# A change to a kernel

A Trainium2 kernel in raw Bass. Each change is traced through the code before it is run; then its result is given, and at the end why.

## The inputs

From the reference program:

~~~python
kernel_name = 'mk_conv_preact_d1_conv_nchw64_12e633'
~~~

The reference program's inputs, by name, type and shape:

~~~text
x: float32 [16, 64, 192, 192]
L0_conv_w1: float32 [8, 16]
L0_conv_b1: float32 [8]
L0_conv_w2: float32 [144, 8]
L0_conv_b2: float32 [144]
L0_conv_lk_filter: float32 [16, 16, 13, 13]
L0_conv_fusion_w: float32 [64, 64]
L0_conv_fusion_b: float32 [64]
~~~

## The kernel

This version passes the check below. Parts that the changes do not touch are left out, as marked.

~~~python
from contextlib import ExitStack
import concourse.bass as bass
from concourse import mybir
F32 = mybir.dt.float32
F16 = mybir.dt.float16
ALU = mybir.AluOpType
ACT = mybir.ActivationFunctionType
AX = mybir.AxisListType
B, C, H, W = 16, 64, 192, 192
ATT = 16
IDT = C - ATT
HID = 8
LK, SK = 13, 3
PH, PW = 4, 2
NQ = H // PH
BY, BM = 4, 4
T = 12
TS = T // 2
P4 = NQ // T
P8 = 2 * P4
NW = W // 4
MW = NW + 1
PIX = P4 * 2 * W
HALF = 2 * W
R = 16
ZROWS = NQ + 1
ZS = 64.0
WS = 1024.0
WF = 48.0
TINY = 1e-30
MID = [(by, m) for by in (1, 2) for m in (0, 1)]
BLOCKS = MID + [(by, m) for by in range(BY) for m in range(-1, BM - 1) if (by, m) not in MID]
NM, NB = len(MID), len(BLOCKS)
NS = NB - NM
NPOS = PH * PW
NT = SK * SK
GN_EPS = 1e-5
EDGE = 6
CHAIN = 32
SCALES_AT = 11
_C = {}
# ... lines 42 to 46 left out
NCONST = _at
def build(nc, x, wbase, consts, tap, out):
    with ExitStack() as ctx:
        def sb(name, shape, dt=F32):
            return ctx.enter_context(nc.sbuf_tensor(name, shape, dt))
        def ps(name, shape):
            return ctx.enter_context(nc.psum_tensor(name, shape, F32))
        def sem(name):
            return ctx.enter_context(nc.semaphore(name))
# ... lines 56 to 124 left out
        same_ready = sem("same_ready")
        conv_done = [sem(f"conv_done{k}") for k in range(3)]
# ... lines 127 to 135 left out
        b_copied = sem("b_copied")
        ab_ready = sem("ab_ready")
        even_ready = sem("even_ready")
        odd_ready = sem("odd_ready")
# ... lines 140 to 142 left out
        z_ready = sem("z_ready")
# ... lines 144 to 153 left out
        mid_ready = sem("mid_ready")
# ... lines 155 to 158 left out
        def c(name):
            a, n = _C[name]
            return cst[:, a:a + n]
        def mid(e):
            n = NM * NPOS
            return m_sum[:, :] if e == 2 else w_mid[:, e * n:(e + 1) * n, :].rearrange("p n m -> p (n m)")
        def same(e):
            return (s_sum if e == 2 else s_base[:, e:e + 1, :]).rearrange("p s n -> p (s n)")
# ... lines 167 to 171 left out
        att_v = x.rearrange("b c (p k l) w -> b k l c p w", k=2, l=2)
        def images(eng, image):
            image(eng, 0, 0, True, False)
            with eng.Fori(0, (B - 2) // 2) as i:
                image(eng, 2 * i + 1, 1, False, False)
                image(eng, 2 * i + 2, 0, False, False)
            image(eng, B - 1, (B - 1) % 2, False, True)
        def wait_apart(eng, waited, count):
            eng.wait_ge(waited, count)
            eng.sem_inc(apart, 1)
        def parts_of_x():
# ... lines 183 to 186 left out
        def _(sp):
            def load_x(b, t, slot, landed, before=None):
                if before is not None:
                    wait_apart(sp, landed, before)
                for k, part, ch in parts_of_x():
                    sp.dma_start(xr[part, bass.ds(slot, 1), :].rearrange("c s (p n) -> c (s p) n", p=P4),
                                 x_v[bass.ds(b, 1), k, ch, bass.ds(P4 * t, P4), :].rearrange("b c p n -> (b c) p n")
                                 ).then_inc(landed, 16)
            def store(b, t, slot, m):
                wait_apart(sp, out_ready, m + 1)
                for k, part, ch in parts_of_x():
                    sp.dma_start(out_v[bass.ds(b, 1), k, ch, bass.ds(P4 * t, P4), :].rearrange("b c p n -> (b c) p n"),
                                 xr[part, bass.ds(slot, 1), :].rearrange("c s (p n) -> c (s p) n", p=P4)
                                 ).then_inc(x_store, 16)
                wait_apart(sp, x_store, 64 * (m + 1))
            base_v = wbase.rearrange("p (e k) -> p e k", e=2)
            sp.dma_start(m_base[:, :, :, :].rearrange("p e k m -> p e (k m)"), base_v[:, :, 0:NM * 128]).then_inc(base_load, 16)
            sp.dma_start(s_base, base_v[:, :, NM * 128:]).then_inc(base_load, 16)
            for m in range(T):
                load_x(0, m, m, x_first[m % 4], 64 * (m // 4) if m >= 4 else None)
            for k in range(R - T):
                if k == 1:
                    sp.wait_ge(same_ready, 3)
                load_x(1, k, T + k, x_load[k % 2], 64 * (k // 2) if k >= 2 else None)
            with sp.Fori(0, B - 2) as b:
                with sp.Fori(0, 4) as g:
                    for u in range(2):
                        m = b * T + g * 2 + u
                        store(b, g * 2 + u, m % R, m)
                        load_x(b + 1, g * 2 + u + 4, m % R, x_load[u], 64 * (6 * b + g + 2))
                with sp.Fori(0, 2) as g:
                    for u in range(2):
                        m = b * T + 8 + g * 2 + u
                        store(b, 8 + g * 2 + u, m % R, m)
                        load_x(b + 2, g * 2 + u, m % R, x_load[u], 64 * (6 * b + g + 6))
            b = B - 2
            for t in range(8):
                store(b, t, (b * T + t) % R, b * T + t)
                load_x(b + 1, t + 4, (b * T + t) % R, x_load[t % 2], 64 * (6 * b + t // 2 + 2))
            for t in range(8, T):
                store(b, t, (b * T + t) % R, b * T + t)
            with sp.Fori(0, T) as t:
                m = (B - 1) * T + t
                store(B - 1, t, m % R, m)
            sp.wait_ge(x_store, 64 * B * T)
# ... lines 232 to 238 left out
        def z_wide_parts(t):
            return [(q0, n, r0, [(0, 128)] if parts[0] == (0, 64) else parts) for q0, n, r0, parts in z_parts(t)]
        SETUP = 14
        @block.gpsimd
        def _(pool):
            def load_att(b, t, par, s):
                if s is not None:
                    pool.wait_ge(z_norm, s - 1)
                for ix in range(PW):
                    for h in range(2):
                        if isinstance(t, int) and t == 0:
                            p0, n, r0 = 0, 5 + h, 1 - h
                        elif isinstance(t, int) and t == T - 1:
                            p0, n, r0 = 45 + h, 3 - h, 0
                        else:
                            p0, n, r0 = P4 * t + 1 + h, P4, 0
                        at = 64 * ix + 32 * h
                        for l in range(2):
                            pool.dma_start(raw[at + 16 * l:at + 16 * l + 16, par, r0:r0 + n, :],
                                           att_v[bass.ds(b, 1), 1 - h, l, 0:ATT, bass.ds(p0, n), :]
                                           .rearrange("b c p w -> (b c) p w")).then_inc(att_load[par], 16)
            load_att(0, 0, 0, None)
            load_att(0, 1, 1, None)
            pool.wait_ge(setup_chain, SETUP)
            nc.gpsimd.partition_all_reduce(magmax[:, :], mags[:, :], 128, bass.bass_isa.ReduceOp.max).then_inc(setup_max, 1)
            def largest(b):
                wait_apart(pool, prep_dve, CHAIN * b + 19)
                nc.gpsimd.partition_all_reduce(wmax[:, :], kmax[:, :], 128,
                                               bass.bass_isa.ReduceOp.max).then_inc(max_ready, 1)
            def middle_blocks(b):
                wait_apart(pool, prep_dve, CHAIN * b + 21)
                nc.gpsimd.tensor_tensor(w_mid[:, :, :],
                                        vtap[:, :].rearrange("p (n o) -> p n o", o=1).to_broadcast([128, 2 * NM * NPOS, ATT]),
                                        c("delta").rearrange("p (o m) -> p o m", o=1).to_broadcast([128, 2 * NM * NPOS, ATT]),
                                        ALU.mult).then_inc(mid_made, 1)
                pool.wait_ge(mid_made, 3 * b + 1)
                nc.gpsimd.tensor_tensor(w_mid[:, :, :], w_mid[:, :, :],
                                        m_base[:, :, :, :].rearrange("p e k (n m) -> p (e k n) m", m=ATT),
                                        ALU.add).then_inc(mid_made, 1)
                pool.wait_ge(mid_made, 3 * b + 2)
                nc.gpsimd.tensor_tensor(m_sum[:, :], mid(0), mid(1), ALU.add).then_inc(mid_made, 1)
            def image(eng, b, par, first, last):
                with eng.Fori(1, T // 2 - 1) as j:
                    for u in range(2):
                        load_att(b, 2 * j + u, u, b * T + 2 * j + u)
                for t in (T - 2, T - 1):
                    load_att(b, t, t % 2, b * T + t)
                if not last:
                    for t in (0, 1):
                        load_att(b + 1, t, t, (b + 1) * T + t)
                    largest(b + 1)
                    middle_blocks(b + 1)
            largest(0)
            middle_blocks(0)
            images(pool, image)
        @block.scalar
        def _(act):
            act.dma_start(cst[:, :], consts).then_inc(const_load, 16)
            act.dma_start(taps[:, :, :], tap.rearrange("p (n t) -> p n t", t=NT)).then_inc(const_load, 16)
            def evacuate(g, par):
                act.wait_ge(fuse_done, g + 1)
                nc.scalar.activation(fus[:, :, 0:HALF], fus[:, :, 0:HALF], ACT.Identity,
                                     bias=c("fb"), scale=unscale[:, par:par + 1]).then_inc(fused_ready, 1)
            def identity_part(g, par):
                for h in range(P4):
                    if not (isinstance(g, int) and g == 0):
                        act.wait_ge(f_split, P4 * g + h - 3)
                    src = xr[0:96, bass.ds(g % R, 1), h * HALF:(h + 1) * HALF].rearrange("p s n -> p (s n)")
                    nc.scalar.activation(f_z[:, h, :], src, ACT.Identity,
                                         bias=shf[0:96, par, 0:1], scale=scl[0:96, par, 0:1]).then_inc(f_norm, 1)
            def conv_part(g, h, s, e):
                act.wait_ge((even_ready, odd_ready)[e], s + 1)
                if h == 0 and e == 0 and not (isinstance(g, int) and g == 0):
                    act.wait_ge(fuse_done, g - 1)
                y = (y_even, y_odd)[e]
                for j in range(4):
                    last = nc.scalar.activation(place(f_hi[:, h, :], j, e), y[32 * j:32 * j + 32, P4 * h:P4 * h + P4, :], ACT.Copy)
                last.then_inc(f_conv, 1)
            def move_a(s, par):
                act.wait_ge(conv_done[0], s + 1)
                if not (isinstance(s, int) and s == 0):
                    act.wait_ge(f_ready, 2 * s)
                a = conv[:, 0, 0:P8 * MW].rearrange("p (a n) -> p a n", a=P8)
                nc.scalar.activation(y_odd[0:64, :, :], a[64:128, :, 0:NW], ACT.Copy, scale=cscale[64:128, par:par + 1])
                nc.scalar.activation(y_odd[64:128, :, :], a[0:64, :, 1:MW], ACT.Copy,
                                     scale=cscale[0:64, par:par + 1]).then_inc(a_moved, 1)
            def copy_b(s, par):
                act.wait_ge(conv_done[1], s + 1)
                nc.scalar.activation(y_even[:, :, :], conv[:, 1, 0:P8 * NW].rearrange("p (a n) -> p a n", a=P8), ACT.Copy,
                                     scale=cscale[:, par:par + 1]).then_inc(b_copied, 1)
            def z_piece(t, par, ipar, s):
                act.wait_ge(att_load[par], 128 * ((s - par) // 2 + 1) if isinstance(s, int) else (s - par) * 64 + 128)
                if not (isinstance(s, int) and s == 0):
                    act.wait_ge(z_ready, s)
                for q0, n, r0, parts in z_parts(t):
                    for a, b in parts:
                        j0 = 2 if a < 64 else 0
                        last = nc.scalar.activation(z_f[a:b, r0:r0 + n, j0:j0 + W], raw[a:b, par, r0:r0 + n, :], ACT.Identity,
                                                    bias=shf[a:b, ipar, 1:2], scale=scl[a:b, ipar, 1:2])
                last.then_inc(z_norm, 1)
                act.wait_ge(z_norm, s + 1)
                for q0, n, r0, parts in z_wide_parts(t):
                    for a, b in parts:
                        for e in range(2):
                            nc.scalar.activation(z_hi[a:b, e, bass.ds(q0, n), :], z_f[a:b, r0:r0 + n, e:4 * MW:4], ACT.Copy)
                act.wait_ge(z_added, s + 1)
                for q0, n, r0, parts in z_wide_parts(t):
                    for a, b in parts:
                        last = nc.scalar.activation(z_hi[a:b, 2, bass.ds(q0, n), :], z_sum[a:b, r0:r0 + n, :], ACT.Copy)
                last.then_inc(z_high, 1)
            def prep_root(b):
                act.wait_ge(prep_dve, CHAIN * b + 4)
                nc.scalar.activation(root[:, :], vg[:, :], ACT.Sqrt).then_inc(root_ready, 1)
            def prep_hidden(b):
                act.wait_ge(prep_dve, CHAIN * b + 14)
                nc.scalar.activation(hid[:, :], hpre[:, :], ACT.Gelu).then_inc(hid_ready, 1)
            def high_of(b, e, s):
                act.wait_ge(mid_made, 3 * b + (3 if e == 2 else 2))
                if s is not None:
                    act.wait_ge(conv_done[e], s)
                nc.scalar.activation(w_hi[:, e, 0:NM, :].rearrange("p k m -> p (k m)"), mid(e), ACT.Copy,
                                     scale=wscale[:, 0:1]).then_inc(mid_high, 1)
            def high_of_fusion(b, par):
                act.wait_ge(prep_dve, CHAIN * b + CHAIN)
                nc.scalar.activation(a_hi[:, par, :], c("fw"), ACT.Copy, scale=avec[:, 0:1]).then_inc(a_high, 1)
            def image(eng, b, par, first, last):
                def step(t):
                    s = b * TS + t
                    at = t if isinstance(t, int) else None
                    old = 1 - par if at == 0 else par
                    begin = first and at == 0
                    ahead = at == TS - 1 and not last
                    if not begin:
                        conv_part(2 * s - 2, 0, s - 1, 1)
                        conv_part(2 * s - 1, 1, s - 1, 0)
                        conv_part(2 * s - 1, 1, s - 1, 1)
                    if at == 0 and not first:
                        high_of(b, 2, s)
                        high_of_fusion(b, par)
                    if at != TS - 1:
                        z_piece(2 * t + 2, 0, par, 2 * s + 2)
                    if not begin:
                        evacuate(2 * s - 2, old)
                    identity_part(2 * s, par)
                    if ahead:
                        prep_root(b + 1)
                    move_a(s, par)
                    if at != TS - 1:
                        z_piece(2 * t + 3, 1, par, 2 * s + 3)
                    elif not last:
                        act.wait_ge(prep_dve, CHAIN * (b + 1) + SCALES_AT)
                        z_piece(0, 0, 1 - par, 2 * s + 2)
                        z_piece(1, 1, 1 - par, 2 * s + 3)
                        copy_b(s, par)
                        evacuate(2 * s - 1, par)
                        prep_hidden(b + 1)
                    identity_part(2 * s + 1, par)
                    if not begin and not ahead:
                        evacuate(2 * s - 1, old)
                    if not ahead:
                        copy_b(s, par)
                    else:
                        high_of(b + 1, 0, s + 1)
                        high_of(b + 1, 1, s + 1)
                    conv_part(2 * s, 0, s, 0)
                step(0)
                with eng.Fori(1, TS - 2) as t:
                    step(t)
                step(TS - 2)
                step(TS - 1)
            for e in range(3):
                act.wait_ge(setup_chain, SETUP + (7 if e == 2 else 6))
                nc.scalar.activation(w_hi[:, e, NM:NB, :].rearrange("p k m -> p (k m)"), same(e), ACT.Copy,
                                     scale=wscale[:, 0:1]).then_inc(same_high, 1)
            act.wait_ge(zeroed, 9)
            prep_root(0)
            act.wait_ge(prep_dve, SCALES_AT)
            for k in range(2):
                z_piece(k, k, 0, k)
            prep_hidden(0)
            for e in range(3):
                high_of(0, e, None)
            high_of_fusion(0, 0)
            images(act, image)
            steps, lpar = B * TS, (B - 1) % 2
            conv_part(2 * steps - 2, 0, steps - 1, 1)
            conv_part(2 * steps - 1, 1, steps - 1, 0)
            conv_part(2 * steps - 1, 1, steps - 1, 1)
# ... lines 427 to 429 left out
        def _(dve):
            def residual(g):
                dve.wait_ge(fused_ready, g + 1)
                dst = xr[:, bass.ds(g % R, 1), :].rearrange("p s (a n) -> p (s a) n", a=P4)
                nc.vector.tensor_tensor(dst, dst, fus[:, :, 0:HALF], ALU.add).then_inc(out_ready, 1)
            def identity_split(g, k):
                if not (isinstance(g, int) and g < 2):
                    dve.wait_ge(fuse_done, g - 1)
                for h in range(P4 + 1):
                    if h < P4:
                        dve.wait_ge(f_norm, P4 * g + h + 1)
                        nc.vector.tensor_copy(f_hi[0:96, k, h * HALF:(h + 1) * HALF], f_z[:, h, :]).then_inc(f_cast, 1)
                    if h > 0:
                        at = slice((h - 1) * HALF, h * HALF)
                        dve.wait_ge(f_cast, P4 * g + h)
                        nc.vector.tensor_tensor(f_lo[0:96, k, at], f_z[:, h - 1, :], f_hi[0:96, k, at],
                                                ALU.subtract).then_inc(f_split, 1)
            def conv_low(g, h, e):
                dve.wait_ge(f_conv, 2 * g + e + 1)
                y = (y_even, y_odd)[e]
                for j in range(4):
                    last = nc.vector.tensor_tensor(place(f_lo[:, h, :], j, e), y[32 * j:32 * j + 32, P4 * h:P4 * h + P4, :],
                                                   place(f_hi[:, h, :], j, e), ALU.subtract)
                if e == 1:
                    last.then_inc(f_ready, 1)
            def even_columns(s, par):
                dve.wait_ge(a_moved, s + 1)
                dve.wait_ge(b_copied, s + 1)
                nc.vector.tensor_tensor(y_odd[:, :, :], y_odd[:, :, :], y_even[:, :, :], ALU.add).then_inc(ab_ready, 1)
                dve.wait_ge(ab_ready, s + 1)
                a = conv[:, 0, 0:P8 * MW].rearrange("p (a n) -> p a n", a=P8)[:, :, 0:NW]
                nc.vector.scalar_tensor_tensor(out=y_even[:, :, :], in0=a, scalar=cscale[:, par:par + 1], in1=y_even[:, :, :],
                                               op0=ALU.mult, op1=ALU.add).then_inc(even_ready, 1)
            def odd_columns(s, par):
                dve.wait_ge(conv_done[2], s + 1)
                dve.wait_ge(even_ready, s + 1)
                nc.vector.scalar_tensor_tensor(out=y_odd[:, :, :], in0=conv[:, 2, 0:P8 * NW].rearrange("p (a n) -> p a n", a=P8),
                                               scalar=cscale[:, par:par + 1], in1=y_odd[:, :, :],
                                               op0=ALU.mult, op1=ALU.subtract).then_inc(odd_ready, 1)
            def z_split(t, s):
                dve.wait_ge(z_norm, s + 1)
                for q0, n, r0, parts in z_wide_parts(t):
                    for a, b in parts:
                        last = nc.vector.tensor_tensor(z_sum[a:b, r0:r0 + n, :], z_f[a:b, r0:r0 + n, 1:4 * MW:4],
                                                       z_f[a:b, r0:r0 + n, 2:4 * MW:4], ALU.add)
                last.then_inc(z_added, 1)
                dve.wait_ge(z_high, s + 1)
                dve.wait_ge(z_added, s + 1)
                for q0, n, r0, parts in z_wide_parts(t):
                    for a, b in parts:
                        rows = bass.ds(q0, n)
                        for e in range(2):
                            nc.vector.tensor_tensor(z_lo[a:b, e, rows, :], z_f[a:b, r0:r0 + n, e:4 * MW:4],
                                                    z_hi[a:b, e, rows, :], ALU.subtract)
                        last = nc.vector.tensor_tensor(z_lo[a:b, 2, rows, :], z_sum[a:b, r0:r0 + n, :],
                                                       z_hi[a:b, 2, rows, :], ALU.subtract)
                last.then_inc(z_ready, 1)
            def statistics(t, m, landed, count):
                dve.wait_ge(landed, count)
                for n in range(3):
                    nc.vector.bn_stats(stats[:, bass.ds(3 * t + n, 1), :].rearrange("p s n -> p (s n)"),
                                       xr[:, bass.ds(m % R, 1), 512 * n:512 * n + 512].rearrange("p s n -> p (s n)")
                                       ).then_inc(stat_done, 1)
            linked = [0]
            def link_of(b, first):
                linked[0] = first
                def link(ins):
                    ins.then_inc(prep_dve, 1)
                    linked[0] += 1
                    dve.wait_ge(prep_dve, CHAIN * b + linked[0])
                return link
            def prepare_mean(b):
                link = link_of(b, 0)
                wait_apart(dve, stat_done, 3 * T * b + 3 * T)
                link(nc.vector.bn_aggr(st[:, 0:2], stats[:, :, :].rearrange("p s n -> p (s n)")))
            def prepare_variance(b):
                link = link_of(b, 1)
                dve.wait_ge(group_mean, b + 1)
                link(nc.vector.tensor_tensor(st[:, 2:3], st[:, 0:1], small[:, 0:1], ALU.subtract))
                link(nc.vector.scalar_tensor_tensor(out=st[:, 3:4], in0=st[:, 2:3], scalar=st[:, 2:3], in1=st[:, 1:2],
                                                    op0=ALU.mult, op1=ALU.add))
                dve.wait_ge(group_stats, b + 1)
                link(nc.vector.tensor_scalar(vg[:, :], small[:, 7:12:4], GN_EPS, None, ALU.add))
            def prepare_scales(b, par):
                link = link_of(b, 4)
                dve.wait_ge(root_ready, b + 1)
                link(nc.vector.reciprocal(rstd[:, :], root[:, :]))
                link(nc.vector.tensor_tensor(newt[:, :], rstd[:, :], rstd[:, :], ALU.mult))
                link(nc.vector.tensor_tensor(newt[:, :], newt[:, :], vg[:, :], ALU.mult))
                link(nc.vector.tensor_scalar(newt[:, :], newt[:, :], -0.5, 1.5, ALU.mult, ALU.add))
                link(nc.vector.tensor_tensor(rstd[:, :], rstd[:, :], newt[:, :], ALU.mult))
                link(nc.vector.tensor_scalar(scl[:, par, :], rstd[:, :], ZS, None, ALU.mult))
                link(nc.vector.scalar_tensor_tensor(out=shf[:, par, :], in0=small[:, 4:9:4], scalar=-1.0, in1=scl[:, par, :],
                                                    op0=ALU.mult, op1=ALU.mult))
                link(nc.vector.tensor_tensor(pooled[:, :], small[:, 14:15], rstd[:, 1:2], ALU.mult))
                link(nc.vector.tensor_scalar(pw1[:, :], c("w1"), pooled[:, 0:1], None, ALU.mult))
            def prepare_kernel(b):
                link = link_of(b, 13)
                dve.wait_ge(hidden_pre, b + 1)
                link(nc.vector.tensor_tensor(hpre[:, :], small[:, 16:16 + HID], c("b1"), ALU.add))
                dve.wait_ge(hid_ready, b + 1)
                link(nc.vector.tensor_tensor(kprod[:, :, :], c("w2").rearrange("p (t j) -> p t j", j=HID),
                                             hid[:, :].rearrange("p (o j) -> p o j", o=1).to_broadcast([128, NT, HID]), ALU.mult))
                link(nc.vector.tensor_reduce(kern[:, :], kprod[:, :, :], AX.X, ALU.add))
                link(nc.vector.tensor_tensor(kern[:, :], kern[:, :], c("b2"), ALU.add))
                link(nc.vector.tensor_reduce(kmax[:, :], kern[:, :], AX.X, ALU.max, apply_absolute_value=True))
                link(nc.vector.tensor_tensor(kmax[:, :], kmax[:, :], lkmax[:, :], ALU.max))
                link(nc.vector.tensor_tensor(vprod[:, :, :], taps[:, :, :],
                                             kern[:, :].rearrange("p (o t) -> p o t", o=1).to_broadcast([128, 2 * NM * NPOS, NT]),
                                             ALU.mult))
                link(nc.vector.tensor_reduce(vtap[:, :], vprod[:, :, :], AX.X, ALU.add))
            def prepare_results(b, par):
                link = link_of(b, 21)
                dve.wait_ge(max_ready, b + 1)
                link(nc.vector.tensor_scalar(wsafe[:, :], wmax[:, :], TINY, None, ALU.max))
                link(nc.vector.tensor_scalar(avec[:, :], wsafe[:, :], c("rows")[:, 0:1], c("rows")[:, 1:2], ALU.mult, ALU.add))
                link(nc.vector.scalar_tensor_tensor(out=fscale[:, 0:1], in0=wsafe[:, :], scalar=magmax[:, 1:2], in1=magmax[:, 0:1],
                                                    op0=ALU.mult, op1=ALU.max))
                link(nc.vector.tensor_scalar(fscale[:, 0:1], fscale[:, 0:1], TINY, None, ALU.max))
                link(nc.vector.reciprocal(fscale[:, 1:2], fscale[:, 0:1]))
                link(nc.vector.tensor_scalar(fscale[:, 1:2], fscale[:, 1:2], WS, None, ALU.mult))
                link(nc.vector.tensor_tensor(avec[:, :], avec[:, :], fscale[:, 1:2], ALU.mult))
                link(nc.vector.tensor_scalar(unscale[:, par:par + 1], fscale[:, 0:1], 1.0 / WS, None, ALU.mult))
                link(nc.vector.tensor_tensor(wsafe[:, :], wsafe[:, :], wscale[:, :], ALU.mult))
                link(nc.vector.reciprocal(wsafe[:, :], wsafe[:, :]))
                link(nc.vector.tensor_scalar(cscale[:, par:par + 1], wsafe[:, :], 1.0 / ZS, None, ALU.mult))
            def low_of(b, e):
                dve.wait_ge(mid_high, 3 * b + e + 1)
                nc.vector.scalar_tensor_tensor(out=w_lo[:, e, 0:NM, :].rearrange("p k m -> p (k m)"),
                                               in0=mid(e), scalar=wscale[:, 0:1],
                                               in1=w_hi[:, e, 0:NM, :].rearrange("p k m -> p (k m)"),
                                               op0=ALU.mult, op1=ALU.subtract).then_inc(mid_ready, 1)
            def low_of_fusion(b, par):
                dve.wait_ge(a_high, b + 1)
                nc.vector.scalar_tensor_tensor(out=a_lo[:, par, :], in0=c("fw"), scalar=avec[:, 0:1], in1=a_hi[:, par, :],
                                               op0=ALU.mult, op1=ALU.subtract).then_inc(a_ready, 1)
            def image(eng, b, par, first, last):
                def stat(t):
                    odd = (t if isinstance(t, int) else stat_odd[0]) % 2
                    count = 64 * (6 * b + (t - odd) // 2 + 1) if isinstance(t, int) else 64 * (6 * b + 1) + 32 * (t - odd)
                    statistics(t, (b + 1) * T + t, x_load[odd], count)
                stat_odd = [0]
                def step(t):
                    s = b * TS + t
                    at = t if isinstance(t, int) else None
                    begin = first and at == 0
                    ahead = at == TS - 1 and not last
                    if not begin:
                        conv_low(2 * s - 2, 0, 1)
                        if at == 0:
                            identity_split(2 * s - 1, 1)
                        conv_low(2 * s - 1, 1, 0)
                        conv_low(2 * s - 1, 1, 1)
                    if at == 0 and not first:
                        low_of(b, 2)
                        low_of_fusion(b, par)
                    if ahead:
                        stat(2 * t + 1)
                        prepare_mean(b + 1)
                    if at != TS - 1:
                        z_split(2 * t + 2, 2 * s + 2)
                    if not begin:
                        residual(2 * s - 2)
                    if not last and at != TS - 1:
                        stat_odd[0] = 0
                        stat(2 * t)
                    if ahead:
                        prepare_variance(b + 1)
                        prepare_scales(b + 1, 1 - par)
                    identity_split(2 * s, 0)
                    if ahead:
                        z_split(0, 2 * s + 2)
                        z_split(1, 2 * s + 3)
                        even_columns(s, par)
                        residual(2 * s - 1)
                        prepare_kernel(b + 1)
                    else:
                        if at != TS - 1:
                            z_split(2 * t + 3, 2 * s + 3)
                        if not last:
                            stat_odd[0] = 1
                            stat(2 * t + 1)
                    if not ahead:
                        if not begin:
                            residual(2 * s - 1)
                        even_columns(s, par)
                    if ahead:
                        low_of(b + 1, 0)
                        low_of(b + 1, 1)
                        prepare_results(b + 1, 1 - par)
                    else:
                        if at == TS - 2 and not last:
                            stat(T - 2)
                        identity_split(2 * s + 1, 1)
                    conv_low(2 * s, 0, 0)
                    odd_columns(s, par)
                step(0)
                with eng.Fori(1, TS - 2) as t:
                    step(t)
                step(TS - 2)
                step(TS - 1)
            nc.vector.memset(z_f[:, :, :], 0.0).then_inc(zeroed, 1)
            for q, h in ((0, 0), (ZROWS - 1, 1)):
# ... lines 633 to 641 left out
            def magnitude(out_, in_):
                setup(nc.vector.scalar_tensor_tensor(out=out_, in0=in_, scalar=-1.0, in1=in_, op0=ALU.mult, op1=ALU.max))
# ... lines 644 to 672 left out
            def low_of_same(e):
                dve.wait_ge(same_high, e + 1)
                nc.vector.scalar_tensor_tensor(out=w_lo[:, e, NM:NB, :].rearrange("p k m -> p (k m)"), in0=same(e),
                                               scalar=wscale[:, 0:1], in1=w_hi[:, e, NM:NB, :].rearrange("p k m -> p (k m)"),
                                               op0=ALU.mult, op1=ALU.subtract).then_inc(same_ready, 1)
            for t in range(T):
                statistics(t, t, x_first[t % 4], 64 * (t // 4 + 1))
            prepare_mean(0)
            low_of_same(0)
            prepare_variance(0)
            prepare_scales(0, 0)
            low_of_same(1)
            for k in range(2):
                z_split(k, k)
            low_of_same(2)
            prepare_kernel(0)
            for e in range(3):
                low_of(0, e)
            prepare_results(0, 0)
            low_of_fusion(0, 0)
            images(dve, image)
            steps = B * TS
            conv_low(2 * steps - 2, 0, 1)
            conv_low(2 * steps - 1, 1, 0)
            conv_low(2 * steps - 1, 1, 1)
            residual(2 * steps - 2)
            residual(2 * steps - 1)
        @block.tensor
        def _(pe):
            def group_means(b):
                pe.wait_ge(prep_dve, CHAIN * b + 1)
                nc.tensor.matmul(small[:, 0:1], c("gx"), st[:, 0:1], start=True, stop=True).then_inc(group_mean, 1)
            def group_all(b):
                pe.wait_ge(prep_dve, CHAIN * b + 3)
                for n, m in enumerate(("gx", "ga", "ca")):
                    last = nc.tensor.matmul(small[:, 4 + 4 * n:8 + 4 * n], c(m), st[:, :], start=True, stop=True)
                last.then_inc(group_stats, 1)
            def generator(b):
                pe.wait_ge(prep_dve, CHAIN * b + 13)
                nc.tensor.matmul(small[:, 16:16 + HID], c("ones"), pw1[:, :], start=True, stop=True).then_inc(hidden_pre, 1)
            def convolve(e, t, s, between):
                at = t if isinstance(t, int) else None
                wide = MW if e == 0 else NW
                out = conv[:, e, 0:P8 * wide].rearrange("p (a n) -> p a n", a=P8)
                whole = (0, 0) if at == TS - 1 else (BY - 1, 0)
                order = [BLOCKS.index(whole)] + [k for k in range(NM, NB) if BLOCKS[k] != whole] + list(range(NM))
                for i, k in enumerate(order):
                    if i in between:
                        between[i]()
                    by, m = BLOCKS[k]
                    n0, n1 = max(0, -m), min(wide, MW - m)
                    a0 = 1 if by == 0 and at == 0 else 0
                    a1 = P8 - 1 if by == BY - 1 and at == TS - 1 else P8
                    rows = bass.ds(P8 * t + by - 1 + a0, a1 - a0)
                    for n, (w, z) in enumerate(((w_hi, z_hi), (w_hi, z_lo), (w_lo, z_hi))):
                        last = nc.tensor.matmul(out[:, a0:a1, n0:n1], w[:, e, k, :], z[:, e, rows, n0 + m:n1 + m],
                                                start=(i == 0 and n == 0), stop=(i == NB - 1 and n == 2))
                last.then_inc(conv_done[e], 1)
            def fuse(g, k, par):
                pe.wait_ge(f_ready, g + 1)
                if not (isinstance(g, int) and g == 0):
                    pe.wait_ge(out_ready, g)
                for a in range(P4):
                    for n, (w, f) in enumerate(((a_hi, f_hi), (a_hi, f_lo), (a_lo, f_hi))):
                        last = nc.tensor.matmul(fus[:, a, 0:HALF], w[:, par, :], f[:, k, a * HALF:(a + 1) * HALF],
                                                start=(n == 0), stop=(n == 2))
                last.then_inc(fuse_done, 1)
            def image(eng, b, par, first, last):
                def step(t):
                    s = b * TS + t
                    at = t if isinstance(t, int) else None
                    old = 1 - par if at == 0 else par
                    in_a, in_b, in_c = {}, {}, {}
                    if not (first and at == 0):
                        in_a[13] = lambda: fuse(2 * s - 2, 0, old)
                        in_b[13] = lambda: fuse(2 * s - 1, 1, old)
                    if at == TS - 1 and not last:
                        in_b[0] = lambda: group_means(b + 1)
                        in_b[4] = lambda: group_all(b + 1)
                        in_b[11] = lambda: generator(b + 1)
                    if first and at == 0:
                        in_a[0] = lambda: pe.wait_ge(same_ready, 1)
                        in_b[0] = lambda: pe.wait_ge(same_ready, 2)
                        in_c[0] = lambda: pe.wait_ge(same_ready, 3)
                    if at == 0:
                        in_a[NS] = lambda: wait_apart(pe, mid_ready, 3 * b + 1)
                        in_b[NS] = lambda: wait_apart(pe, mid_ready, 3 * b + 2)
                        in_c[NS] = lambda: wait_apart(pe, mid_ready, 3 * b + 3)
                    pe.wait_ge(z_ready, 2 * s + 2)
                    if not (first and at == 0):
                        pe.wait_ge(even_ready, s)
                    convolve(0, t, s, in_a)
                    if not (first and at == 0):
                        pe.wait_ge(b_copied, s)
                    convolve(1, t, s, in_b)
                    if not (first and at == 0):
                        pe.wait_ge(odd_ready, s)
                    convolve(2, t, s, in_c)
                    if at == 0:
                        wait_apart(pe, a_ready, b + 1)
                step(0)
                with eng.Fori(1, TS - 2) as t:
                    step(t)
                step(TS - 2)
                step(TS - 1)
            pe.wait_ge(setup_chain, 1)
            nc.tensor.matmul(small[:, 16:16 + HID], c("ones"), abs1[:, :], start=True, stop=True).then_inc(bound_sum, 1)
            group_means(0)
            group_all(0)
            generator(0)
            images(pe, image)
            fuse(B * T - 2, 0, (B - 1) % 2)
            fuse(B * T - 1, 1, (B - 1) % 2)
def layouts(x, w1, b1, w2, b2, lk, fw, fb):
    import numpy as np
    ix, iy, ci = np.meshgrid(np.arange(PW), np.arange(PH), np.arange(ATT), indexing="ij")
    ix, iy, ci = ix.ravel(), iy.ravel(), ci.ravel()
    ox, oyl, oyh, co = np.meshgrid(np.arange(PW), np.arange(2), np.arange(2), np.arange(ATT), indexing="ij")
    ox, oy, co = ox.ravel(), (2 * oyh + oyl).ravel(), co.ravel()
    wbase = np.zeros((128, 2, NB, 128), lk.dtype)
    tap = np.zeros((128, 2, NM, NPOS, NT), np.float16)
    for e in range(2):
        for k, (by, m) in enumerate(BLOCKS):
            ky = PH * by + iy[:, None] - oy[None, :]
            kx = 2 * (2 * m + ix[:, None] - ox[None, :] + 2) + e
# ... lines 798 to 808 left out
    cc = np.concatenate([np.tile(np.arange(ATT, C), 2), np.tile(np.arange(ATT), 2)])
# ... lines 810 to 831 left out
def kernel(**inputs):
# ... lines 833 to 839 left out
    args = [nc.dram_tensor(n, a.shape, mybir.dt.from_np(a.dtype), kind="ExternalInput").ap() for n, a in arrays.items()]
    out = nc.dram_tensor("out", (B, C, H, W), F32, kind="ExternalOutput").ap()
# ... lines 842 to 845 left out
~~~

## The check

Each version is built for the chip and then run in the instruction-level simulator with its race detector on. The run must end, and the outputs must be finite and agree with the reference within bounds. A version can fail by a data race, a semaphore race, a deadlock, NaN or inf, wrong values, a read of memory that it has not written, or a refusal by the build. The simulator fills memory that was never written with NaN and refuses most reads of bytes that still belong to an earlier tile.

## Change 1, to the kernel above

~~~diff
--- before.py
+++ after.py
@@ -278,18 +278,20 @@
                 pool.wait_ge(mid_made, 3 * b + 2)
                 nc.gpsimd.tensor_tensor(m_sum[:, :], mid(0), mid(1), ALU.add).then_inc(mid_made, 1)
             def image(eng, b, par, first, last):
-                with eng.Fori(1, T // 2 - 1) as j:
+                load_att(b, 3, 1, b * T + 3)
+                with eng.Fori(2, T // 2 - 1) as j:
                     for u in range(2):
                         load_att(b, 2 * j + u, u, b * T + 2 * j + u)
                 for t in (T - 2, T - 1):
                     load_att(b, t, t % 2, b * T + t)
                 if not last:
-                    for t in (0, 1):
-                        load_att(b + 1, t, t, (b + 1) * T + t)
+                    for t in range(3):
+                        load_att(b + 1, t, t % 2, (b + 1) * T + t)
                     largest(b + 1)
                     middle_blocks(b + 1)
             largest(0)
             middle_blocks(0)
+            load_att(0, 2, 0, 2)
             images(pool, image)
         @block.scalar
         def _(act):
@@ -373,33 +375,38 @@
                         conv_part(2 * s - 1, 1, s - 1, 0)
                         conv_part(2 * s - 1, 1, s - 1, 1)
                     if at == 0 and not first:
-                        high_of(b, 2, s)
-                        high_of_fusion(b, par)
+                        for e in range(3):
+                            high_of(b, e, s)
+                        evacuate(2 * s - 2, old)
                     if at != TS - 1:
                         z_piece(2 * t + 2, 0, par, 2 * s + 2)
-                    if not begin:
+                    if at != 0:
                         evacuate(2 * s - 2, old)
                     identity_part(2 * s, par)
                     if ahead:
                         prep_root(b + 1)
-                    move_a(s, par)
+                    if at != 0:
+                        move_a(s, par)
                     if at != TS - 1:
                         z_piece(2 * t + 3, 1, par, 2 * s + 3)
                     elif not last:
                         act.wait_ge(prep_dve, CHAIN * (b + 1) + SCALES_AT)
                         z_piece(0, 0, 1 - par, 2 * s + 2)
+                        copy_b(s, par)
                         z_piece(1, 1, 1 - par, 2 * s + 3)
+                        prep_hidden(b + 1)
+                        evacuate(2 * s - 1, par)
+                    if at == 0 and not first:
+                        evacuate(2 * s - 1, old)
+                    if at == 0:
+                        if not first:
+                            high_of_fusion(b, par)
+                        move_a(s, par)
                         copy_b(s, par)
-                        evacuate(2 * s - 1, par)
-                        prep_hidden(b + 1)
                     identity_part(2 * s + 1, par)
-                    if not begin and not ahead:
+                    if at != 0 and not ahead:
                         evacuate(2 * s - 1, old)
-                    if not ahead:
                         copy_b(s, par)
-                    else:
-                        high_of(b + 1, 0, s + 1)
-                        high_of(b + 1, 1, s + 1)
                     conv_part(2 * s, 0, s, 0)
                 step(0)
                 with eng.Fori(1, TS - 2) as t:
@@ -502,12 +509,14 @@
                 link = link_of(b, 0)
                 wait_apart(dve, stat_done, 3 * T * b + 3 * T)
                 link(nc.vector.bn_aggr(st[:, 0:2], stats[:, :, :].rearrange("p s n -> p (s n)")))
-            def prepare_variance(b):
+            def prepare_deviation(b):
                 link = link_of(b, 1)
                 dve.wait_ge(group_mean, b + 1)
                 link(nc.vector.tensor_tensor(st[:, 2:3], st[:, 0:1], small[:, 0:1], ALU.subtract))
                 link(nc.vector.scalar_tensor_tensor(out=st[:, 3:4], in0=st[:, 2:3], scalar=st[:, 2:3], in1=st[:, 1:2],
                                                     op0=ALU.mult, op1=ALU.add))
+            def prepare_variance(b):
+                link = link_of(b, 3)
                 dve.wait_ge(group_stats, b + 1)
                 link(nc.vector.tensor_scalar(vg[:, :], small[:, 7:12:4], GN_EPS, None, ALU.add))
             def prepare_scales(b, par):
@@ -576,51 +585,55 @@
                     ahead = at == TS - 1 and not last
                     if not begin:
                         conv_low(2 * s - 2, 0, 1)
-                        if at == 0:
-                            identity_split(2 * s - 1, 1)
+                    if ahead:
+                        identity_split(2 * s - 1, 1)
+                        stat(T - 1)
+                        prepare_mean(b + 1)
                         conv_low(2 * s - 1, 1, 0)
                         conv_low(2 * s - 1, 1, 1)
-                    if at == 0 and not first:
-                        low_of(b, 2)
-                        low_of_fusion(b, par)
-                    if ahead:
-                        stat(2 * t + 1)
-                        prepare_mean(b + 1)
-                    if at != TS - 1:
-                        z_split(2 * t + 2, 2 * s + 2)
-                    if not begin:
+                        prepare_deviation(b + 1)
                         residual(2 * s - 2)
-                    if not last and at != TS - 1:
-                        stat_odd[0] = 0
-                        stat(2 * t)
-                    if ahead:
                         prepare_variance(b + 1)
                         prepare_scales(b + 1, 1 - par)
-                    identity_split(2 * s, 0)
-                    if ahead:
+                        identity_split(2 * s, 0)
                         z_split(0, 2 * s + 2)
+                        even_columns(s, par)
                         z_split(1, 2 * s + 3)
-                        even_columns(s, par)
+                        prepare_kernel(b + 1)
                         residual(2 * s - 1)
-                        prepare_kernel(b + 1)
                     else:
+                        if not begin:
+                            identity_split(2 * s - 1, 1)
+                            conv_low(2 * s - 1, 1, 0)
+                            conv_low(2 * s - 1, 1, 1)
+                        if at == 0 and not first:
+                            residual(2 * s - 2)
+                            z_split(2, 2 * s + 2)
+                            for e in range(3):
+                                low_of(b, e)
+                        elif at != TS - 1:
+                            z_split(2 * t + 2, 2 * s + 2)
+                        if at != 0:
+                            residual(2 * s - 2)
+                            if not last:
+                                stat_odd[0] = 1
+                                stat(2 * t - 1)
+                        identity_split(2 * s, 0)
                         if at != TS - 1:
                             z_split(2 * t + 3, 2 * s + 3)
+                        if at == 0 and not first:
+                            prepare_results(b, par)
                         if not last:
-                            stat_odd[0] = 1
-                            stat(2 * t + 1)
-                    if not ahead:
+                            stat_odd[0] = 0
+                            stat(2 * t)
                         if not begin:
                             residual(2 * s - 1)
                         even_columns(s, par)
-                    if ahead:
-                        low_of(b + 1, 0)
-                        low_of(b + 1, 1)
-                        prepare_results(b + 1, 1 - par)
-                    else:
+                        if at == 0 and not first:
+                            low_of_fusion(b, par)
                         if at == TS - 2 and not last:
+                            stat(T - 3)
                             stat(T - 2)
-                        identity_split(2 * s + 1, 1)
                     conv_low(2 * s, 0, 0)
                     odd_columns(s, par)
                 step(0)
@@ -679,6 +692,7 @@
                 statistics(t, t, x_first[t % 4], 64 * (t // 4 + 1))
             prepare_mean(0)
             low_of_same(0)
+            prepare_deviation(0)
             prepare_variance(0)
             prepare_scales(0, 0)
             low_of_same(1)
@@ -693,6 +707,7 @@
             images(dve, image)
             steps = B * TS
             conv_low(2 * steps - 2, 0, 1)
+            identity_split(2 * steps - 1, 1)
             conv_low(2 * steps - 1, 1, 0)
             conv_low(2 * steps - 1, 1, 1)
             residual(2 * steps - 2)
@@ -710,13 +725,14 @@
             def generator(b):
                 pe.wait_ge(prep_dve, CHAIN * b + 13)
                 nc.tensor.matmul(small[:, 16:16 + HID], c("ones"), pw1[:, :], start=True, stop=True).then_inc(hidden_pre, 1)
-            def convolve(e, t, s, between):
+            def convolve(e, t, between, start, end):
                 at = t if isinstance(t, int) else None
                 wide = MW if e == 0 else NW
                 out = conv[:, e, 0:P8 * wide].rearrange("p (a n) -> p a n", a=P8)
                 whole = (0, 0) if at == TS - 1 else (BY - 1, 0)
                 order = [BLOCKS.index(whole)] + [k for k in range(NM, NB) if BLOCKS[k] != whole] + list(range(NM))
-                for i, k in enumerate(order):
+                for i in range(start, end):
+                    k = order[i]
                     if i in between:
                         between[i]()
                     by, m = BLOCKS[k]
@@ -727,7 +743,8 @@
                     for n, (w, z) in enumerate(((w_hi, z_hi), (w_hi, z_lo), (w_lo, z_hi))):
                         last = nc.tensor.matmul(out[:, a0:a1, n0:n1], w[:, e, k, :], z[:, e, rows, n0 + m:n1 + m],
                                                 start=(i == 0 and n == 0), stop=(i == NB - 1 and n == 2))
-                last.then_inc(conv_done[e], 1)
+                if end == NB:
+                    last.then_inc(conv_done[e], 1)
             def fuse(g, k, par):
                 pe.wait_ge(f_ready, g + 1)
                 if not (isinstance(g, int) and g == 0):
@@ -742,34 +759,50 @@
                     s = b * TS + t
                     at = t if isinstance(t, int) else None
                     old = 1 - par if at == 0 else par
-                    in_a, in_b, in_c = {}, {}, {}
-                    if not (first and at == 0):
-                        in_a[13] = lambda: fuse(2 * s - 2, 0, old)
-                        in_b[13] = lambda: fuse(2 * s - 1, 1, old)
-                    if at == TS - 1 and not last:
-                        in_b[0] = lambda: group_means(b + 1)
-                        in_b[4] = lambda: group_all(b + 1)
-                        in_b[11] = lambda: generator(b + 1)
-                    if first and at == 0:
-                        in_a[0] = lambda: pe.wait_ge(same_ready, 1)
-                        in_b[0] = lambda: pe.wait_ge(same_ready, 2)
-                        in_c[0] = lambda: pe.wait_ge(same_ready, 3)
+                    begin = first and at == 0
+                    def old_a():
+                        pe.wait_ge(z_ready, 2 * s + 2)
+                        if begin:
+                            pe.wait_ge(same_ready, 1)
+                        else:
+                            pe.wait_ge(even_ready, s)
+                    def old_b():
+                        if begin:
+                            pe.wait_ge(same_ready, 2)
+                        else:
+                            pe.wait_ge(b_copied, s)
+                    def old_c():
+                        if begin:
+                            pe.wait_ge(same_ready, 3)
+                        else:
+                            pe.wait_ge(odd_ready, s)
+                    def middle(e):
+                        wait_apart(pe, mid_ready, 3 * b + e + 1)
+                        convolve(e, t, {}, NS, NB)
+                    fuse_0, fuse_1 = [(lambda: None) if begin else (lambda k=k: fuse(2 * s - 2 + k, k, old)) for k in range(2)]
                     if at == 0:
-                        in_a[NS] = lambda: wait_apart(pe, mid_ready, 3 * b + 1)
-                        in_b[NS] = lambda: wait_apart(pe, mid_ready, 3 * b + 2)
-                        in_c[NS] = lambda: wait_apart(pe, mid_ready, 3 * b + 3)
-                    pe.wait_ge(z_ready, 2 * s + 2)
-                    if not (first and at == 0):
-                        pe.wait_ge(even_ready, s)
-                    convolve(0, t, s, in_a)
-                    if not (first and at == 0):
-                        pe.wait_ge(b_copied, s)
-                    convolve(1, t, s, in_b)
-                    if not (first and at == 0):
-                        pe.wait_ge(odd_ready, s)
-                    convolve(2, t, s, in_c)
-                    if at == 0:
+                        old_a()
+                        convolve(0, t, {}, 0, NS)
+                        old_b()
+                        convolve(1, t, {8: fuse_0}, 0, NS)
+                        old_c()
+                        convolve(2, t, {6: fuse_1}, 0, NS // 2)
+                        middle(0)
+                        middle(1)
+                        convolve(2, t, {}, NS // 2, NS)
+                        middle(2)
                         wait_apart(pe, a_ready, b + 1)
+                    else:
+                        in_b, in_c = {11: fuse_1}, {}
+                        if at == TS - 1 and not last:
+                            in_b = {2: lambda: group_means(b + 1), 8: lambda: group_all(b + 1), 14: fuse_1}
+                            in_c = {1: lambda: generator(b + 1)}
+                        old_a()
+                        convolve(0, t, {11: fuse_0}, 0, NB)
+                        old_b()
+                        convolve(1, t, in_b, 0, NB)
+                        old_c()
+                        convolve(2, t, in_c, 0, NB)
                 step(0)
                 with eng.Fori(1, TS - 2) as t:
                     step(t)
~~~

### Trace

1. Hunks in order.
- Pool: `load_att` for piece 2 of each image moves ahead by one image. It touches `raw` and `att_load`.
- ACT step: all three `high_of` calls move to step 0. In step 0, `evacuate(2 * s - 1, old)`, `high_of_fusion`, `move_a` and `copy_b` are regrouped. The ahead step swaps `copy_b` with `z_piece(1)` and `prep_hidden` with `evacuate`.
- DVE: `prepare_variance` is split into a deviation (links 1, 2) and a variance (link 3). `identity_split(2 * s - 1, 1)` moves to the next step. The `stat` calls shift, and `low_of` and `prepare_results` move to step 0. The tail gains `identity_split(2 * steps - 1, 1)`.
- PE: `convolve` takes a range `start, end`. Step 0 splits its passes at `NS` and `NS // 2`, and both fuses get new places.

2. Pool. Does every piece still load once? Image b issues 3, then j = 2..4 gives 4..9, then 10 and 11, then pieces 0, 1, 2 of the next image. Piece 2 of image 0 comes from `load_att(0, 2, 0, 2)`, which waits z_norm >= 1. Parity order is 0,2,4.. and 1,3,5.., so the `att_load` counts match `z_piece`. The piece-2 prefetch waits z_norm (b+1)*12+1, which ACT supplies in its ahead step with `z_piece(0, ...)`. That call needs nothing from `largest(b + 1)`. Closed.

3. DVE statistics. Is each of tiles 0..11 taken? Step 0 takes 0; step t = 1..3 takes 2t-1 and 2t; step 4 takes 7, 8, then 9 and 10; the ahead step takes 11. In the loop at t = 1, `stat(2 * t - 1)` counts 64*(6b+1)+32*(1-1), the first odd load of that image, as needed. Tile 10 needs the store of tile 6, and step 4 has already run `residual(2 * s - 1)`, tile 7. All twelve are covered, and `stat_done` still reaches 36 per image.

4. DVE links. The deviation starts at link 1 and makes two, reaching 3; `group_all` waits 32b+3; the variance starts at 3 and reaches 4, which `prep_root` awaits. `prepare_results` still ends at 32. The counts hold.

5. `identity_split(2s-1)` one step later: does ACT starve? In step 1, ACT runs three `conv_part` calls, `z_piece`, `evacuate(0)`, then `identity_part(2)`, which needs f_split 5..8. DVE in step 1 runs `conv_low(0, 0, 1)` and then `identity_split(1, 1)`, giving f_split 5..8 with no need of ACT's later work. `f_hi` rows 0:96 of slot 1 are guarded by fuse_done >= g-1. `f_ready` for tile 1 fires at `conv_low(2 * s - 1, 1, 1)`, after the split on the same queue, and its earlier writes stand behind the `f_cast` waits and queue order. `fuse(1, 1)` then waits f_ready >= 2. Closed.

6. The ahead step, s = 5. PE: `fuse_0` at i = 11 of pass 0 waits f_ready 11, and the `conv_low` calls feed `fuse_1` at i = 14 of pass 1. `group_means` at i = 2 waits link 1, `group_all` at i = 8 link 3, `generator` at i = 1 of pass 2 link 13. The scales need `prep_root`, which follows `evacuate(10 - 2 = 8)` and `identity_part(10)`. `fuse_0` in pass 0 precedes all of that. `copy_b(5)` needs conv_done[1] >= 6, which follows `fuse_1`; `z_piece(1)` needs z_ready from `z_split(0)`. DVE runs `even_columns` between the two splits, and its b_copied comes before ACT's `z_piece(1)`. No cycle appears.

7. `w_hi` rewriting in step 0. `high_of(b, e, s)` waits conv_done[e] >= s, so the previous image's readers are done. PE's `middle(e)` waits mid_ready 3b+e+1 before using the new weights. `evacuate(..., old)` reads the other `unscale` column than `prepare_results(b, par)` writes. These are guarded.

8. PE step 0, by numbers. `BLOCKS` holds by in 0..3 and m in `range(-1, BM - 1)` = -1..2, so NB = 16, NM = 4, NS = 12 and `NS // 2` = 6. `convolve(1, t, {8: fuse_0}, 0, NS)` runs i = 0..11, so i = 8 occurs and `fuse_0` is issued. `convolve(2, t, {6: fuse_1}, 0, NS // 2)` runs `for i in range(start, end)` = 0..5. Is key 6 ever met? The test `if i in between:` sees 0, 1, 2, 3, 4, 5 only. The second half, `convolve(2, t, {}, NS // 2, NS)`, starts at i = 6 but is given an empty dictionary. The `middle` calls also pass `{}`. So `fuse_1` is never called in any step 0.

9. Does another call make up for it? For image 0, step 0, `begin` makes `fuse_1` a no-op, so nothing is lost. Steps 1..5 of image 0 issue tiles 0..9: fuse_done = 10. Image 1, step 0, s = 6, issues `fuse(10)`: fuse_done = 11. Tile 11, `fuse(11, 1, old)`, is missing. Step 1 would issue `fuse(12)` and `fuse(13)`, never 11.

10. Consequences in image 1, step 0.
- ACT passes `evacuate(10)` on fuse_done >= 11, then `z_piece(2)`, `identity_part(12)` and `z_piece(3)`, and meets `evacuate(2 * s - 1, old)` with `act.wait_ge(fuse_done, g + 1)` = 12. The value stays at 11. The later `high_of_fusion(b, par)` is behind it on the same queue.
- DVE does `low_of(1, 0..2)` and `prepare_results`, takes `stat(0)`, then stops in `residual(11)` on fused_ready >= 12.
- PE passes the three `middle` waits (mid_ready 4, 5, 6 come from `low_of`), finishes pass 2, then stops at `wait_apart(pe, a_ready, b + 1)` = 2. `low_of_fusion(1, par)` makes that, after `residual(11)` on DVE and after a_high from ACT.
- PE would have to pass `a_ready` before any later fuse could raise fuse_done to 12. ACT waits for PE, PE waits for DVE, DVE waits for ACT.

The Trainium skill's page on debugging hangs names an unsatisfiable set of semaphore waits as a kernel-level cause of a hang; this is one.

11. Could something fail earlier, in image 0? `small` in PSUM: `group_all` waits link 3, after the deviation reads column 0; `generator` waits link 13, after `shf` and `pooled` read `small`. So PE writes and DVE reads of that bank are ordered. `fus`: each fuse waits out_ready >= g. `y_even`: `copy_b` follows `move_a`, which waits f_ready >= 2s. `conv_part(2s-1, 1, ...)` overwrites slot 1 only after `evacuate(2s-3)` earlier on ACT's queue. No earlier fault is found. `place` and `z_parts` are partly left out, and their use does not change.

12. Weighing: the missing `fuse_1` is certain on every schedule and stops ACT, DVE and PE in the first step of image 1. It precedes any output comparison. The forecast is a hang.

Verdict before the run: it deadlocks (chance of passing: 2 in 100).

### Result

The version deadlocked.

~~~text
DeadlockException: Deadlock detected!
simulate(): machine quiescent with 6 timeline(s) still parked — deadlock:
  Core 0: DVE waits for ACT, ACT waits for PE, PE waits for DVE.
  The program has branches, so an instruction said to be still to come may never run.
  Core 0: DVE is stuck at I-11995 (FusedRegOps, just before kernel.py:441): fused_ready (Sem121) is 11 and must be >= 12. ACT I-2105 (Activation, kernel.py:302) adds 1 on each pass of its loop, and ACT is stuck in that loop at I-2177; 25 more instructions would add to it.
  Core 0: ACT is stuck at I-2177 (Activation, kernel.py:302): fuse_done (Sem120) is 11 and must be >= 12. PE I-8576 (Matmult, kernel.py:754) adds 1 on each pass of its loop, and PE is stuck in that loop at I-8679; 22 more instructions would add to it.
  Core 0: PE is stuck at I-8679 (EventSemaphore, just after kernel.py:744): a_ready (Sem149) is 1 and must be >= 2. DVE I-4980 (TensorScalarPtr, kernel.py:573) would add 1, but comes 5 instructions after I-11995, where DVE is stuck; 2 more instructions would add to it.
  Core 0: PL is stuck at I-11739 (FusedRegOps, just before kernel.py:257): z_norm (Sem133) is 16 and must be >= 17. ACT I-2115 (Activation, kernel.py:338) adds 1 on each pass of its loop, and ACT is stuck in that loop at I-2177; 21 more instructions would add to it.
  Core 0: SP is stuck at I-461 (EventSemaphore, just before kernel.py:198): out_ready (Sem122) is 11 and must be >= 12. DVE I-4817 (TensorTensor, kernel.py:441) adds 1 on each pass of its loop, and DVE is stuck in that loop at I-11995; 25 more instructions would add to it.
~~~

## Trying a fix

Steps 8 to 10 of the trace found this: `{6: fuse_1}` lies outside the range 0..5, so tile 11 is never fused. Hence ACT stands at fuse_done 11 of 12, DVE at fused_ready 11 of 12 and PE at a_ready 1 of 2.

~~~diff
--- before.py
+++ after.py
@@ -787,5 +787,5 @@
                         convolve(1, t, {8: fuse_0}, 0, NS)
                         old_c()
-                        convolve(2, t, {6: fuse_1}, 0, NS // 2)
+                        convolve(2, t, {5: fuse_1}, 0, NS // 2)
                         middle(0)
                         middle(1)
~~~

Key 5 is met in the first half, so tile 11 is fused before the `a_ready` wait. There `fuse_1` needs f_ready 12 and out_ready 11; DVE gives both before `low_of`, needing only `fuse_0` from PE. The other keys 8, 11, 14, 2 and 1 lie in their ranges. The main risk is a race that the hang hid in the later images, in the reordered weights or scales; recounting their waits shows none. Chance of passing: 88 in 100.

The patched version passed the check.

The check passed, which confirms that with tile 11 fused in step 0 the cycle is gone and no fault hidden behind it shows; the patched version was not run on a chip. The patch cures the fault: key 5 lies in 0..5 and every moved call stays. It adds no wait beyond the two that `fuse` itself makes, on `f_ready` and `out_ready`, and gives up no part of the change. By the code, `{6: fuse_1}` handed to the second half would also serve (not run).

## Why change 1 failed

The rule comes from the code: `convolve` runs a callback only if its key lies in the range given to that same call, end exclusive. Before the change `in_a[13]` and `in_b[13]` lay within full passes of 16 blocks, so both fuses ran.

Reordering `evacuate` and `residual` alone would not mend it: `fuse(12)` waits for out_ready 12, which needs tile 11 (not run). A chip would hang too: tile 11's increment is absent from the program.

The trace in hindsight. Step 8 decided the case, and steps 9 and 10 hold with it.

Step 6 is false: "`fuse_0` at i = 11 of pass 0 waits f_ready 11". At s = 5 the call is `fuse(8)`, which waits for `g + 1` = 9.

Step 1 is false: "All three `high_of` calls move to step 0". `high_of(b, 2, s)` already stood there; two moved. Its "`low_of` and `prepare_results` move to step 0" is loose in the same way: `low_of(b, 2)` already stood there, and two `low_of` calls moved.

Neither touches the verdict. The first run got through image 0's six steps without a reported fault, and the patched version passed the whole check, so the left-out `place` and `z_parts` of step 11 did not matter to the result and no second fault showed in the check.

To carry over. When a loop that fires callbacks by index is split into ranges, check that each callback's key lies inside the range of the very call that receives it, with the end exclusive. Then count the semaphore that the callback would raise.
